# A change to a kernel

A Trainium2 kernel in raw Bass. Each change is traced through the code before it is run; then its result is given, and at the end why.

## The inputs

From the reference program:

~~~python
kernel_name = 'mk_adaln_d2_jaxref_r8_f68f57'
~~~

The reference program's inputs, by name, type and shape:

~~~text
L0_attn_hidden_states: float32 [2, 1024, 128]
L0_attn_Wq: float32 [1024, 128]
L0_attn_Wk: float32 [256, 128]
L0_attn_Wv: float32 [256, 128]
L0_attn_Wo: float32 [128, 1024]
L0_ffn_gate_w: float32 [32, 128]
L0_ffn_w1: float32 [32, 128, 96]
L0_ffn_w3: float32 [32, 128, 96]
L0_ffn_w2: float32 [32, 96, 128]
L0_ffn_e_bias: float32 [32]
L0_c: float32 [2, 128]
L0_wmod: float32 [128, 768]
L1_attn_W_q: float32 [128, 128]
L1_attn_b_q: float32 [128]
L1_attn_W_k: float32 [128, 128]
L1_attn_b_k: float32 [128]
L1_attn_W_v: float32 [128, 128]
L1_attn_b_v: float32 [128]
L1_attn_W_o: float32 [128, 128]
L1_attn_b_o: float32 [128]
L1_ffn_ln1_w: float32 [128]
L1_ffn_ln2_w: float32 [128]
L1_ffn_Wq: float32 [128, 128]
L1_ffn_bq: float32 [128]
L1_ffn_Wk: float32 [128, 32]
L1_ffn_bk: float32 [32]
L1_ffn_Wv: float32 [128, 32]
L1_ffn_bv: float32 [32]
L1_ffn_qn_w: float32 [8]
L1_ffn_kn_w: float32 [8]
L1_ffn_Wg: float32 [8, 8]
L1_ffn_bg: float32 [8]
L1_ffn_Wo: float32 [128, 128]
L1_ffn_bo: float32 [128]
L1_ffn_Wr: float32 [128, 8]
L1_ffn_br: float32 [8]
L1_ffn_W1: float32 [8, 128, 512]
L1_ffn_b1: float32 [8, 512]
L1_ffn_W2: float32 [8, 256, 128]
L1_ffn_b2: float32 [8, 128]
L1_c: float32 [2, 128]
L1_wmod: float32 [128, 768]
~~~

## The kernel

This version passes the check below. Parts that the changes do not touch are left out, as marked.

~~~python
from contextlib import ExitStack
import numpy as np
import concourse.bass as bass
from concourse import mybir
F32 = mybir.dt.float32
F32R = mybir.dt.float32r
BF16 = mybir.dt.bfloat16
U32 = mybir.dt.uint32
ALU = mybir.AluOpType
ACT = mybir.ActivationFunctionType
AX = mybir.AxisListType.X
P = 128
B, S, D = 2, 1024, 128
T = B * S
NT = T // P
NC = T // 512
TPB = S // P
CPB = S // 512
NH, NKV = 16, 4
REP = NH // NKV
MASKED = -1e30
LN_EPS, RMS_EPS = 1e-5, 1e-6
class Core:
    pass
def column(ap, n, inner):
    return ap.unsqueeze(2).broadcast_to((P, n, inner))
def max_jobs():
    jobs = []
    for qt in range(TPB):
        for ch in range(qt // 4 + 1):
            n = 512 // keys_in(qt, ch)
            jobs += [(qt, ch, h, n) for h in range(0, REP, n)]
    return jobs
def keys_in(qt, ch):
    return min((ch + 1) * 512, (qt + 1) * P) - ch * 512
def stage_load(nc, k, a):
    with ExitStack() as c:
        sem = lambda n: c.enter_context(nc.semaphore(n))
        sb = lambda n, s, d=F32: c.enter_context(nc.sbuf_tensor(n, s, d))
        loaded, silu_done, mod_done, chain, masks_ready = (sem("ld_loaded"), sem("ld_silu"), sem("ld_mod"),
                                                           sem("ld_chain"), sem("ld_masks"))
        cT = sb("cT", [P, 2, B])
        sig = sb("cT_sig", [P, 2, B])
        wmod = sb("wmod", [P, 2, 6 * D])
        masks = sb("masks_f32", [P, 2, P])
        halves = k.rB[:, 0:4 * P].rearrange("p (a n) -> p a n", a=4)
        tmp = sb("mod_tmp", [P, 3, 8])
        first = [
            (halves[:, :, :], a["halves"]), (cT[:, :, :], a["cT"]), (wmod[:, 0, :], a["wmod"][:, 0, :]), (k.ident[:, :], a["ident"]),
            (masks[:, :, :], a["masks"]), (wmod[:, 1, :], a["wmod"][:, 1, :]),
            (k.x[:, :, :], a["x"].rearrange("b (t p) d -> p (b t) d", p=P)), (k.wv0[:, :], a["wv0"]),
        ]
        later = [
            (k.dec[:, :], a["dec"]), (k.rope[:, :, :, :], a["rope"]),
            (k.iota[:, :], a["iota"]), (k.headmask[:, :], a["headmask"]), (k.headsel[:, :], a["headsel"]),
            (k.cols[:, :], a["cols"]), (k.rows[:, :], a["rows"].broadcast_to((P, k.rows.shape[1]))),
            (k.gate0[:, :], a["gate0"]), (k.lin_w[:, :], a["lin_w"]),
            (k.lin_wo[:, :], a["lin_wo"]), (k.ffn_w[:, :], a["ffn_w"]), (k.wg[:, :], a["wg"]),
            (k.wo1[:, :], a["wo1"]), (k.wr[:, :], a["wr"]), (k.b2[:, :], a["b2"]),
        ]
        k.n_params = len(later)
        with nc.Block() as block:
            @block.sync
            def _(sp):
                for dst, src in first:
# ... lines 66 to 71 stand in the diff
                nc.scalar.activation(sig[:, :, :], cT[:, :, :], ACT.Sigmoid).then_inc(silu_done, 1)
            @block.tensor
            def _(pe):
                pe.wait_ge(chain, 2)
                for layer in range(2):
                    for j in range(6):
                        last = nc.tensor.matmul(k.bank(layer)[:, 2 * j:2 * j + 2], wmod[:, layer, j * D:(j + 1) * D],
                                                cT[:, layer, :], start=True, stop=True)
                last.then_inc(mod_done, 1)
            @block.vector
            def _(dve):
                n = [0]
                def link(ins):
# ... lines 85 to 90 stand in the diff
                link(nc.vector.tensor_copy(k.ident_bf[:, :], k.ident[:, :]))
                nc.vector.memset(k.one_col[:, :], 1.0)
                nc.vector.memset(k.ones[:, :], 1.0)
                nc.vector.memset(k.eps[:, 0:1], LN_EPS)
                link(nc.vector.memset(k.eps[:, 1:2], RMS_EPS))
                link(nc.vector.tensor_copy(k.halves[:, :, :, :].rearrange("p a b n -> p (a b) n"), halves[:, :, :]))
                dve.wait_ge(mod_done, 1)
                for layer in range(2):
                    m = k.mod[:, layer, :, :].rearrange("p j b -> p (j b)")
                    ins = nc.vector.tensor_copy(m, k.bank(layer)[:, 0:12])
                link(ins)
                scales = k.mod[:, :, 1::3, :]
                link(nc.vector.tensor_scalar(scales, scales, 1.0, None, ALU.add))
                g = k.mod[:, :, 2::3, :]
                neg, big, sign = (tmp[:, i, :].rearrange("p (l j b) -> p l j b", l=2, j=2) for i in range(3))
                link(nc.vector.tensor_scalar(neg, g, -1.0, None, ALU.mult))
                link(nc.vector.tensor_tensor(big, g, neg, ALU.max))
                link(nc.vector.tensor_scalar(big, big, 0.25, None, ALU.max))
                link(nc.vector.tensor_scalar(sign, g, 0.0, 2.0, ALU.is_ge, ALU.mult))
                link(nc.vector.scalar_tensor_tensor(out=g, in0=sign, scalar=-1.0, in1=big,
                                                    op0=ALU.add, op1=ALU.mult))
def stage_ln(nc, k, name, dst, scale, shift, y=None, pre=None, tiles=None, rms=None):
    (chain, scaled, turned, added, spread, stds, ready, xn_dve, xn_act, back, out_full, tile_full, tile_taken,
     squared, r_std, r_ready) = k.ln_sems
    used = k.ln_used
    k.ln_used = Core()
    k.ln_used.all = used.all + NC
    k.ln_used.turns = used.turns + (NC if y is not None else 0)
    k.ln_used.tiles = used.tiles + (NT if tiles else 0)
    st, mv, std, rs, nb = k.ln_st, k.ln_mv, k.ln_std, k.ln_rs, k.ln_nb
    xn = k.tmp0
    sq = k.tmp1_flat
    width = tiles[1] if tiles else 0
    def chunk(ap, ch):
        return ap[:, ch * 512:(ch + 1) * 512]
# ... lines 126 to 131 stand in the diff
                if pre:
                    pe.wait_ge(scaled, ch + 1)
                for t in range(4 * ch, 4 * ch + 4):
                    ins = nc.tensor.transpose(k.bank(ch)[:, (t % 4) * P:(t % 4 + 1) * P],
                                              y[:, t * P:(t + 1) * P], k.ident[:, :])
                ins.then_inc(turned, 1)
            def turn_back(ch):
                pe.wait_ge(xn_dve, used.all + ch + 1)
                pe.wait_ge(xn_act, used.all + ch + 1)
                for t in range(4 * ch, 4 * ch + 4):
                    ins = nc.tensor.transpose(k.bank(4 + ch)[:, (t % 4) * P:(t % 4 + 1) * P], xn[:, t, :],
                                              k.ident[:, :])
                ins.then_inc(back, 1)
            def use(ch):
                w = tiles[0]
                if y is not None and ch == 0:
                    pe.wait_ge(added, used.turns + NC)
                pe.wait_ge(out_full, used.all + ch + 1)
                if rms:
                    pe.wait_ge(squared, ch + 1)
                for t in range(4 * ch, 4 * ch + 4):
                    if ch:
                        pe.wait_ge(tile_taken, used.tiles + t - 3)
                    if rms:
                        nc.tensor.matmul(k.bank(t % 4)[:, width:width + 1], sq[:, t * P:(t + 1) * P],
                                         k.one_col[:, :], start=True, stop=True)
                    nc.tensor.matmul(k.bank(t % 4)[:, 0:width], dst[:, t * P:(t + 1) * P], w,
                                     start=True, stop=True, skip_group_check=True).then_inc(tile_full, 1)
            if y is not None:
                for ch in range(NC):
                    turn(ch)
            for ch in range(NC):
                turn_back(ch)
                if tiles and ch:
                    use(ch - 1)
            if tiles:
                use(NC - 1)
        @block.vector
        def _(dve):
            n = [k.ln_links]
            def link(ins):
                n[0] += 1
                ins.then_inc(chain, 1)
                dve.wait_ge(chain, n[0])
            def measure(ch):
                t4 = four(ch)
                if y is not None:
                    dve.wait_ge(turned, used.turns + ch + 1)
                    src = k.bank(ch).rearrange("p (t d) -> p t d", t=4)
                    nc.vector.tensor_tensor(k.x[:, t4, :], src, k.x[:, t4, :], ALU.add).then_inc(added, 1)
                    dve.wait_ge(added, used.turns + ch + 1)
                for t in range(4 * ch, 4 * ch + 4):
                    ins = nc.vector.bn_stats(st[:, t, :], k.x[:, t, :])
                link(ins)
                for t in range(4 * ch, 4 * ch + 4):
                    ins = nc.vector.bn_aggr(mv[:, t, :], st[:, t, :])
                ins.then_inc(spread, 1)
            def centre(ch):
                t4 = four(ch)
                dve.wait_ge(stds, used.all + ch + 1)
                link(nc.vector.reciprocal(rs[:, t4], std[:, t4]))
                nc.vector.scalar_tensor_tensor(out=nb[:, t4], in0=mv[:, t4, 0], scalar=-1.0, in1=rs[:, t4],
                                               op0=ALU.mult, op1=ALU.mult).then_inc(ready, 1)
# ... lines 195 to 269 left out
def stage_attention64(nc, k, name, hT, wqk, wo, y):
    G = NKV * B
    hd = 64
    scale = float(hd) ** -0.5
# ... lines 274 to 300 left out
    with ExitStack() as c:
# ... lines 302 to 329 left out
        block = c.enter_context(nc.Block())
        @block.tensor
        def _(pe):
# ... lines 333 to 373 left out
            def scores(g, par, half, slot):
# ... lines 375 to 378 left out
                qA, qB, kH, kL = k.qA[par], k.qB[par], k.kH[par], k.kL[par]
                pe.wait_ge(p_full, NSLOT * g + slot + 1)
                region = score_banks(slot)
                for ch in range(kt // 4, CPB):
# ... lines 383 to 385 left out
                    ins = nc.tensor.matmul(region[:, lo:hi], kL[0:hd + 1, kt * P:(kt + 1) * P],
                                           qB[0:hd + 1, h, lo:hi], start=False, stop=True)
# ... lines 388 to 425 left out
        def _(dve):
            def consume(kind, i, n, par, group):
                bank = W(i_of(n))
                n = total(n)
                if kind == "proj":
                    dve.wait_ge(q_hi, NPROJ * group + i + 1)
                    u, ch = divmod(i, CPB)
                    cols = slice(ch * 512, (ch + 1) * 512)
                    if u == 0:
                        ins = nc.vector.tensor_tensor(k.kL[par][0:hd, cols], bank[0:hd, :],
                                                      k.kH[par][0:hd, cols].bitcast(F32), ALU.subtract)
                    else:
                        for i in range(2):
                            h = 2 * (u - 1) + i
                            ins = nc.vector.tensor_tensor(k.qA[par][hd:2 * hd, h, cols], bank[i * hd:(i + 1) * hd, :],
                                                          k.qA[par][0:hd, h, cols].bitcast(F32), ALU.subtract)
                elif kind == "max":
                    dve.wait_ge(w_full, n + 1)
                    qt, ch, h0, n_h = MAX[i]
                    out = k.mraw[:, ch, :].rearrange("p (h t) -> p h t", t=TPB)[:, h0:h0 + n_h, qt]
                    width = keys_in(qt, ch)
                    ins = nc.vector.tensor_reduce(out, bank[:, 0:n_h * width].rearrange("p (h w) -> p h w", w=width),
                                                  AX, ALU.max)
                else:
                    dve.wait_ge(w_full, n + 1)
                    ins = nc.vector.tensor_scalar(k.mT[0:16, i, :], bank[0:16, 0:P], -1.0, None, ALU.mult)
                ins.then_inc(w_free, 1)
                if kind == "max" and i == NMAX - 1:
                    dve.wait_ge(w_free, n + 3)
                    nc.vector.tensor_tensor(k.mmax[:, :], k.mraw[:, 0, :], k.mraw[:, 1, :],
                                            ALU.max).then_inc(m_ready, 1)
            def take_fin(i, n, b):
                dve.wait_ge(w_full, total(n) + 1)
                yc = y[:, b * S + i * 512:b * S + (i + 1) * 512]
                nc.vector.tensor_tensor(yc, W(i_of(n)), yc, ALU.add).then_inc(w_free, 1)
            def copy_out(g, h, ch):
                dve.wait_ge(pt_free, TPB * (REP * g + h) + 4 * (ch + 1) + PTR)
                dve.wait_ge(on_done, REP * g + h + 1)
                cols = slice(ch * 512, (ch + 1) * 512)
                nc.vector.tensor_copy(k.oU[0:65, h, cols], O[0:65, cols]).then_inc(oU_full, 1)
            def recips(g):
                dve.wait_ge(sum_ld, 16 * g)
                nc.vector.reciprocal(k.rs[:, :], k.sm[:, :]).then_inc(rec_done, 1)
            def normalise(g, h):
                if h == 0:
                    dve.wait_ge(rec_ld, 16 * g)
                o = k.oN[(h % 2) * hd:(h % 2 + 1) * hd, h // 2, :]
                nc.vector.tensor_tensor(o, k.oU[0:hd, h, :], k.rB[0:hd, h * S:(h + 1) * S], ALU.mult)\
                    .then_inc(on_done, 1)
            def step(g, par, half, half1, prep, fin_):
                jobs = plan(prep, fin_)
                for slot in range(NSLOT):
                    if fin_ and slot == 0:
                        recips(g)
                    if fin_ and slot % TPB == NORM_SLOT:
                        normalise(g, slot // TPB)
                    for kind, i, n in jobs[slot]:
                        if kind == "fin":
                            take_fin(i, (base(g), n), 1 - par)
                        else:
                            consume(kind, i, (base(g), n), 1 - par, g + 1)
                    if slot % TPB >= TPB - CPB:
                        copy_out(g, slot // TPB, slot % TPB - (TPB - CPB))
            dve.sem_inc(w_free, 2)
            dve.sem_inc(oU_full, CPB)
# ... lines 491 to 498 stand in the diff
            recips(G)
            for h in range(REP):
                normalise(G, h)
            for i in range(NFIN):
                take_fin(i, (base(G - 1), NFIN + i), 1)
        @block.scalar
        def _(act):
            def round_high(i, n, par, group):
                if i == 0 and not (isinstance(group, int) and group == 0):
                    act.wait_ge(pt_free, heads(REP * (group - 1)))
                act.wait_ge(w_full, total(n) + 1)
                u, ch = divmod(i, CPB)
                cols = slice(ch * 512, (ch + 1) * 512)
                if u == 0:
                    ins = nc.scalar.copy(k.kH[par][:, cols], W(i_of(n)))
                else:
                    for i in range(2):
                        ins = nc.scalar.copy(k.qA[par][0:hd, 2 * (u - 1) + i, cols], W(i_of(n))[i * hd:(i + 1) * hd, :])
                ins.then_inc(q_hi, 1)
            def step(g, par, half, half1, prep, fin_):
                jobs = plan(prep, fin_)
                for slot in range(NSLOT):
                    kt = slot % TPB
                    act.wait_ge(s_full, NSLOT * g + slot + 1)
                    act.wait_ge(pt_free, NSLOT * g + slot + 1)
                    nc.scalar.activation(k.PT[:, slot % PTR, kt * P:S], score_banks(slot)[:, kt * P:S], ACT.Exp,
                                         scale=scale).then_inc(p_full, 1)
                    for kind, i, n in jobs[slot]:
                        if kind == "proj":
                            round_high(i, (base(g), n), 1 - par, g + 1)
            act.sem_inc(p_full, 2)
            act.sem_inc(pt_free, PTR)
            for kind, i, n in sum(plan(True, False), []):
                if kind == "proj":
                    round_high(i, (0, n), 0, 0)
            steps(act, step)
        @block.gpsimd
        def _(pool):
            def prep_v(group):
                kv, par = divmod(group, B)
                if group >= 2:
                    pool.wait_ge(pt_free, heads(REP * (group - 1)))
                nc.gpsimd.tensor_copy(k.Vg[par][:, :, 0:hd], k.V[:, par * TPB:(par + 1) * TPB,
                                                                kv * hd:(kv + 1) * hd]).then_inc(v_done, 1)
            for p in range(2):
                nc.gpsimd.memset(k.Vg[p][:, :, 64:65], 1.0)
            prep_v(0)
            for g in range(G):
                for slot in range(NSLOT):
                    kt = slot % TPB
                    pool.wait_ge(p_full, NSLOT * g + slot + 3)
                    tile = k.PT[:, slot % PTR, kt * P:(kt + 1) * P]
                    nc.gpsimd.affine_select(tile, tile, [[1, P]], ALU.is_ge, 0.0, base=0,
                                            channel_multiplier=-1).then_inc(masked, 1)
                    if slot == 2 and g + 1 < G:
                        prep_v(g + 1)
        @block.sync
        def _(sp):
            def load(group):
                kv, par = divmod(group, B)
                if group >= 2:
                    sp.wait_ge(q_hi, NPROJ * (group - 1))
                sp.dma_start(k.wqk[:, par, :], wqk[kv]).then_inc(in_ld[par], 16)
            def copy_q(group):
                sp.wait_ge(q_hi, NPROJ * (group + 1))
                sp.dma_start(k.qB[group % 2][0:hd, :, :].bitcast(F32), k.qA[group % 2][0:hd, :, :].bitcast(F32))\
                    .then_inc(qb_ld[group % 2], 16)
            def rows(group, last):
                row = k.qB[group % 2][hd:hd + 1, :, :].bitcast(F32).rearrange("o h q -> o (h q)")
# ... lines 568 to 577 left out
            def spread(g):
# ... lines 579 to 582 left out
                sp.dma_start(k.rB[0:hd, :], rec_dram.broadcast_to((hd, REP * S))).then_inc(rec_ld, 16)
# ... lines 584 to 605 left out
def stage_attention8(nc, k, name, q_dram, k_dram, o_dram, oT):
    G = NKV * B
    hd = D // NH
    scale = float(hd) ** -0.5
    TERMS = 4 * hd
# ... lines 611 to 657 left out
    with ExitStack() as c:
# ... lines 659 to 670 left out
        kZero = [k.kL[0][:, :], k.kL[1][:, :], k.qA[1][:, 2, :]]
# ... lines 672 to 680 left out
        with nc.Block() as block:
# ... lines 682 to 807 left out
            def _(act):
                def copy_out(n):
                    g, (qc, kt) = n // NU, UNITS[n % NU]
                    act.wait_ge(pv_done, n + 1)
                    if qc == 0 and g > 1:
                        act.wait_ge(on_done, g - 1)
                    nc.scalar.copy(oU[g % 2][:, qc * 512:(qc + 1) * 512], k.bank(O_BANK)).then_inc(o_copied, 1)
                for n in range(STEPS + LAG):
                    if n < STEPS:
                        lo = unit_lo(n)
                        if n >= RING:
                            act.wait_ge(pv_done, n - RING + 1)
                        for at, (i, hs) in enumerate(score_jobs(n)):
                            s = first_score[n] + at
                            act.wait_ge(s_full, s + 1)
                            dst = probs(n)[:, hs[0]:hs[-1] + 1:2, lo:512]
                            src = score_bank(s)[:, 0:len(hs) * (512 - lo)].rearrange("p (a q) -> p a q", a=len(hs))
                            nc.scalar.activation(dst, src, ACT.Exp, scale=scale).then_inc(p_done, 1)
                    if n >= LAG and (n - LAG) % NU in (3, NU - 1):
                        copy_out(n - LAG)
            @block.gpsimd
            def _(pool):
                nc.gpsimd.memset(k.qA[1][:, :, :].bitcast(F32), 0.0).then_inc(cleared, 1)
                pool.wait_ge(cleared, 1)
                for at in (TERMS, 64 + TERMS):
                    ins = nc.gpsimd.memset(kOne[2][at:at + 1, :].bitcast(F32), 1.0)
                ins.then_inc(cleared, 1)
                for n in range(STEPS):
                    if on_diagonal(n):
                        lo = unit_lo(n)
                        pool.wait_ge(p_done, first_score[n + 1])
                        tile = probs(n)[:, :, lo:lo + P]
                        nc.gpsimd.affine_select(tile, tile, [[0, REP], [1, P]], ALU.is_ge, 0.0, base=0,
                                                channel_multiplier=-1).then_inc(masked, 1)
            @block.sync
            def _(sp):
# ... lines 844 to 865 left out
                def gather_sums(g):
                    sp.wait_ge(o_copied, 2 * g + 2)
                    for h in range(REP):
                        row = CT * h + hd
# ... lines 870 to 878 left out
                def store(g):
                    kv, b = divmod(g, B)
                    sp.wait_ge(on_done, g + 1)
                    for h in range(REP):
                        sp.dma_start(o_dram[kv * REP + h, :, b * S:(b + 1) * S],
                                     k.oN8[CT * h:CT * h + hd, :]).then_inc(o_st, 16)
# ... lines 885 to 910 left out
def stage_combine(nc, k, name, E, logits, comb_dram, gated, e_bias):
    with ExitStack() as c:
# ... lines 913 to 921 left out
        at = sb("at", [P, NT, 8], U32)
# ... lines 923 to 925 left out
        with nc.Block() as block:
            if gated:
                @block.scalar
                def _(act):
                    nc.scalar.activation(score[:, :, :], logits[:, :, :], ACT.Sigmoid).then_inc(scored, 1)
# ... lines 931 to 966 left out
            def _(pe):
                pe.wait_ge(weights, 1)
                for t in range(NT):
                    ins = nc.tensor.transpose(k.bank(t // 4)[0:E, (t % 4) * P:(t % 4 + 1) * P], comb[:, t, :],
                                              k.ident[:, :])
                    if t % 4 == 3:
                        ins.then_inc(turned, 1)
            @block.sync
            def _(sp):
                sp.wait_ge(copied, NC)
                rows = comb_dram.rearrange("(e r) t -> e r t", r=copies)
                for r in range(copies):
                    sp.dma_start(rows[:, r, :], k.cT[0:E, :]).then_inc(stored, 16)
                sp.wait_ge(stored, 16 * copies)
def stage_experts(nc, k, name, E, M, MT, hT, wa, wb, wd, bias, comb_dram, b2, finish, prepare=None):
    with ExitStack() as c:
# ... lines 983 to 999 left out
        NLD = 16 * (parts + (bias is not None))
# ... lines 1001 to 1008 left out
        ACTF = ACT.Silu if bias is None else ACT.Sigmoid
# ... lines 1010 to 1021 left out
        with nc.Block() as block:
            @block.sync
            def _(sp):
                def one(x, e):
                    return x[bass.ds(e, 1)].rearrange("o p n -> (o p) n")
                def load_up(e, par):
                    sp.dma_start(wUp[:, par, 0:MT * M], one(wa, e)).then_inc(ld_up[par], 16)
                    sp.dma_start(wUp[:, par, MT * M:UP], one(wb, e)).then_inc(ld_up[par], 16)
                def load_down(e, par):
                    sp.dma_start(wD[0:M, par, :], one(wd, e)).then_inc(ld_dn[par], 16)
                def load(e, par):
                    for q in range(parts):
                        sp.dma_start(k.cb[q * M // parts:(q + 1) * M // parts, par, :],
                                     comb_dram[bass.ds(parts * e + q, 1), :].broadcast_to((M // parts, T)))\
                            .then_inc(ld[par], 16)
                    if bias is not None:
                        sp.dma_start(bi[:, par, :], one(bias, e)).then_inc(ld[par], 16)
                for e in range(2):
                    load_up(e, e)
                    load_down(e, e)
                load(0, 0)
                load(1, 1)
                with sp.Fori(1, E // 2) as j:
                    for par in range(2):
                        sp.wait_ge(w_low, 2 * (2 * j + par - 1))
                        load_up(2 * j + par, par)
                        load_down(2 * j + par, par)
                        sp.wait_ge(f_full, JOBS * (2 * j + par - 1))
                        load(2 * j + par, par)
            @block.tensor
            def _(pe):
# ... lines 1053 to 1064 left out
                def down(e, par, i):
# ... lines 1066 to 1069 left out
                    opens = b2 is None and isinstance(e, int) and e == 0 and m == 0
# ... lines 1071 to 1076 left out
                if b2 is not None:
# ... lines 1078 to 1096 left out
            def _(act):
# ... lines 1098 to 1112 left out
                def expert(e, par, half, first=False, last=False):
                    if bias is not None:
                        act.wait_ge(ld[par], NLD * (half + 1))
                    for i in range(JOBS):
# ... lines 1117 to 1123 left out
                        if bias is None:
# ... lines 1125 to 1133 left out
                if b2 is None:
# ... lines 1135 to 1138 left out
            def _(pool):
                def low(n, out, whole, high):
                    pool.wait_ge(w_high, n + 1)
                    pool.sem_inc(passed, 1)
                    nc.gpsimd.tensor_tensor(out, whole, high.bitcast(F32), ALU.subtract).then_inc(w_low, 1)
                if b2 is not None:
                    for ch in range(NC):
                        prepare(pool, ch).then_inc(prepared, 1)
                with pool.Fori(0, E // 2) as j:
                    for par in range(2):
                        low(4 * j + 2 * par, wL[par], wUp[:, par, :], wH[par])
                        low(4 * j + 2 * par + 1, dL[par], wD[0:M, par, :], dH[par])
            @block.vector
            def _(dve):
# ... lines 1153 to 1163 left out
                def expert(e, par, half, first=False, last=False):
                    dve.wait_ge(ld[par], NLD * (half + 1))
                    for i in range(JOBS):
# ... lines 1167 to 1172 left out
                        if bias is None:
# ... lines 1174 to 1184 left out
                if b2 is not None:
# ... lines 1186 to 1189 left out
def stage_linear(nc, k, hT, y):
    with ExitStack() as c:
# ... lines 1192 to 1205 left out
        with nc.Block() as block:
# ... lines 1207 to 1247 left out
            def _(act):
                for t in range(NT):
                    act.wait_ge(taken, t + 1)
                    nc.scalar.activation(qkv[:, t, 0:2 * D], qkv[:, t, 0:2 * D], ACT.Relu,
                                         scale=k.dec[:, t % TPB:t % TPB + 1]).then_inc(decayed, 1)
                for ch in range(NC):
                    act.wait_ge(q_turned, ch + 1)
                    nc.scalar.copy(qT[:, ch * 512:(ch + 1) * 512], k.bank(4 + ch)).then_inc(qT_ready, 1)
                for t in range(NT):
                    act.wait_ge(den_done, t + 1)
                    nc.scalar.copy(o[:, t, :], k.bank(t % 4)[:, 0:D]).then_inc(o_copied, 1)
                for ch in range(NC):
                    act.wait_ge(o_turned, ch + 1)
                    nc.scalar.copy(oT[:, ch * 512:(ch + 1) * 512], k.bank(4 + ch)).then_inc(oT_ready, 1)
            @block.vector
            def _(dve):
                nc.vector.memset(qkv[:, :, 3 * D:3 * D + 1], 1.0).then_inc(ones, 1)
                for t in range(NT):
                    dve.wait_ge(proj, t + 1)
                    nc.vector.tensor_tensor(qkv[:, t, 0:3 * D], k.bank(t % 2)[:, 0:3 * D], k.row("lin_b"),
                                            ALU.add).then_inc(taken, 1)
                for b in range(B):
                    dve.wait_ge(kv_full, b + 1)
                    nc.vector.tensor_tensor(KV[:, b, 0:D], k.bank(2 + b)[:, 0:D], k.headmask[:, :], ALU.mult)
                    nc.vector.tensor_scalar(KV[:, b, D:D + NH], k.headsel[:, :], k.bank(2 + b)[:, D:D + 1], None,
                                            ALU.mult).then_inc(kv_ready, 1)
                for b in range(B):
                    for t in range(b * TPB, (b + 1) * TPB):
                        dve.wait_ge(out_full, t + 1)
                        nc.vector.tensor_scalar(den[:, t, :], k.bank(t % 4)[:, D:D + NH], RMS_EPS, None, ALU.add)\
                            .then_inc(den_done, 1)
                    tiles = slice(b * TPB, (b + 1) * TPB)
                    dve.wait_ge(den_done, (b + 1) * TPB)
                    nc.vector.reciprocal(rden[:, tiles, :], den[:, tiles, :]).then_inc(rec_done, 1)
                    dve.wait_ge(rec_done, b + 1)
                    dve.wait_ge(o_copied, (b + 1) * TPB)
                    ov = o[:, tiles, :].rearrange("p t (h e) -> p (t h) e", h=NH)
                    r = rden[:, tiles, :].rearrange("p t h -> p (t h)")
                    nc.vector.tensor_tensor(ov, ov, column(r, TPB * NH, D // NH), ALU.mult).then_inc(o_ready, 1)
                for ch in range(NC):
                    dve.wait_ge(y_full, ch + 1)
                    nc.vector.tensor_scalar(y[:, ch * 512:(ch + 1) * 512], k.bank(ch), k.col("lin_bo"),
                                            k.mod_col(1, 2, ch // CPB), ALU.add, ALU.mult)
def stage_rope(nc, k, qkv, q_dram, k_dram):
    HQK = NH + NKV
    hd = D // NH
    with ExitStack() as c:
# ... lines 1295 to 1305 left out
        with nc.Block() as block:
            @block.vector
            def _(dve):
# ... lines 1309 to 1313 left out
                for b in range(B):
                    x = qkv[:, tiles(b), 0:HQK * hd].rearrange("p t (h e) -> p t h e", h=HQK)
                    o = r[:, tiles(b), :].rearrange("p t (h e) -> p t h e", h=HQK)
                    s = sq[:, tiles(b), :].rearrange("p t (h e) -> p t h e", h=HQK)
                    cos, sin = (k.rope[:, i, :, :].unsqueeze(2).broadcast_to((P, TPB, HQK, hd // 2)) for i in range(2))
                    lo, hi = slice(0, hd // 2), slice(hd // 2, hd)
# ... lines 1320 to 1326 left out
                for b in range(B):
# ... lines 1328 to 1330 left out
                    nc.vector.tensor_scalar(ms[:, 0, heads(b)], ms[:, 0, heads(b)], 1.0 / hd, RMS_EPS, ALU.mult,
                                            ALU.add).then_inc(var_ready, 1)
                for b in range(B):
# ... lines 1334 to 1336 left out
                    nc.vector.tensor_tensor(rv, rv, column(ms[:, 2, heads(b)], TPB * HQK, hd),
# ... lines 1338 to 1349 left out
            def _(act):
                nc.scalar.copy(k.VP[:, :, :, 0:hd], qkv[:, :, HQK * hd:].rearrange("p t (v e) -> p t v e", v=NKV))
                for b in range(B):
                    act.wait_ge(rotated, b + 1)
                    nc.scalar.activation(sq[:, tiles(b), :], r[:, tiles(b), :], ACT.Square).then_inc(sq_ready, 1)
                for b in range(B):
                    act.wait_ge(var_ready, b + 1)
                    nc.scalar.activation(ms[:, 1, heads(b)], ms[:, 0, heads(b)], ACT.Sqrt).then_inc(std_ready, 1)
                for ch in range(NC):
                    cols = slice(ch * 512, (ch + 1) * 512)
                    act.wait_ge(turned, ch + 1)
                    nc.scalar.activation(qh[:, cols], k.bank(ch), ACT.Copy, scale=k.col("q_w")).then_inc(high, 1)
                    nc.scalar.activation(kh[:, cols], k.bank(4 + ch)[0:32, :], ACT.Copy,
                                         scale=k.col("k_w")[0:32, :]).then_inc(high, 1)
            @block.tensor
            def _(pe):
                for t in range(NT):
                    if t % TPB == 0:
                        pe.wait_ge(ready, t // TPB + 1)
                    cols = slice((t % 4) * P, (t % 4 + 1) * P)
                    nc.tensor.transpose(k.bank(t // 4)[:, cols], r[:, t, 0:D], k.ident[:, :])
                    ins = nc.tensor.transpose(k.bank(4 + t // 4)[0:32, cols], r[:, t, D:D + 32], k.ident[:, :])
                    if t % 4 == 3:
                        ins.then_inc(turned, 1)
            @block.gpsimd
            def _(pool):
                nc.gpsimd.memset(k.VP[:, :, :, hd:hd + 1], 1.0)
                nc.gpsimd.memset(k.VP[:, :, :, hd + 1:], 0.0).then_inc(padded, 1)
                pool.wait_ge(padded, 1)
                nc.gpsimd.memset(k.qA[0][:, :, :].bitcast(F32), 0.0)
                for stack in (k.kL[0], k.kL[1], k.kH[0], k.kH[1]):
                    ins = nc.gpsimd.memset(stack[:, :].bitcast(F32), 0.0)
                ins.then_inc(padded, 1)
                pool.wait_ge(padded, 2)
                for at in (4 * hd, 64 + 4 * hd):
                    for p in range(2):
                        nc.gpsimd.memset(k.kH[p][at:at + 1, :].bitcast(F32), 1.0)
            @block.sync
            def _(sp):
                for b in range(B):
                    sp.wait_ge(low, 2 * CPB * (b + 1))
                    for part in range(2):
                        cols = slice(part * T + b * S, part * T + (b + 1) * S)
                        for copy in range(2):
                            at = (2 * part + copy) * hd
                            sp.dma_start(k_dram[:, at:at + hd, b * S:(b + 1) * S],
                                         kh[:, cols].bitcast(F32)).then_inc(stored, 16)
                            at = (2 * copy + part) * hd
                            sp.dma_start(q_dram[:, at:at + hd, b * S:(b + 1) * S],
                                         qh[:, cols].bitcast(F32)).then_inc(stored, 16)
                sp.wait_ge(stored, 16 * 8 * B)
def stage_gate(nc, k, hT, oT, h2T, ln, w, bias, logits):
    g = sq = k.tmp1_flat
    E = logits.shape[2]
    with ExitStack() as c:
# ... lines 1405 to 1412 left out
        with nc.Block() as block:
# ... lines 1414 to 1448 left out
            def _(act):
                for ch in range(NC):
                    act.wait_ge(gate_full, ch + 1)
                    nc.scalar.activation(chunk(g, ch), k.bank(ch), ACT.Sigmoid, bias=k.col("bg")).then_inc(gated, 1)
                for ch in range(NC):
                    act.wait_ge(updated, ch + 1)
                    nc.scalar.activation(chunk(sq, ch), chunk(hT, ch), ACT.Square).then_inc(squared, 1)
                    act.wait_ge(sums_full, ch + 1)
                    nc.scalar.activation(k.rms_std[:, 4 * ch:4 * ch + 4], by_tile(ch)[:, :, E], ACT.Sqrt,
                                         bias=k.eps[:, 1:2], scale=1.0 / D).then_inc(r_std, 1)
# ... lines 1459 to 1501 left out
def stage_finish(nc, k, y, out):
    with ExitStack() as c:
# ... lines 1504 to 1506 left out
        with nc.Block() as block:
            @block.tensor
            def _(pe):
                for t in range(NT):
                    ins = nc.tensor.transpose(k.bank(t // 4)[:, (t % 4) * P:(t % 4 + 1) * P],
                                              y[:, t * P:(t + 1) * P], k.ident[:, :])
                    if t % 4 == 3:
                        ins.then_inc(turned, 1)
            @block.vector
            def _(dve):
                for ch in range(NC):
                    dve.wait_ge(turned, used.turns + ch + 1)
                    t4 = slice(4 * ch, 4 * ch + 4)
                    nc.vector.tensor_tensor(k.x[:, t4, :], k.bank(ch).rearrange("p (t d) -> p t d", t=4),
                                            k.x[:, t4, :], ALU.add).then_inc(added, 1)
            @block.sync
            def _(sp):
                for ch in range(NC):
                    t4 = slice(4 * ch, 4 * ch + 4)
                    sp.wait_ge(added, used.turns + ch + 1)
                    sp.dma_start(rows[:, t4, :], k.x[:, t4, :]).then_inc(stored, 16)
                sp.wait_ge(stored, 16 * NC)
COLS = ["lin_bo", "bg", "ffn_bo", "ln1", "ln2", "q_w", "k_w"]
ROWS = [("e_bias", 32), ("lin_b", 3 * D), ("ffn_b", 192), ("br", 8)]
def program(nc, a, out):
    k = Core()
    with ExitStack() as c:
# ... lines 1534 to 1543 left out
        k.kL = [sb(f"kL{p}", [P, S], F32R) for p in range(2)]
# ... lines 1545 to 1565 left out
        k.tmp0 = k.tmp0_flat.rearrange("p (t d) -> p t d", t=NT)
        k.tmp1_flat = k.rB[:, T:2 * T]
        k.tmp1 = k.tmp1_flat.rearrange("p (t d) -> p t d", t=NT)
        k.rope_out = oUf[:, 0:NT * 160].rearrange("p (t n) -> p t n", t=NT)
        k.rope_sq = k.rB[:, 0:NT * 160].rearrange("p (t n) -> p t n", t=NT)
        k.wqk = sb("wqk", [P, 2, 3 * P])
        k.woG = sb("woG", [P, 2, D])
        k.mraw = sb("mraw", [P, 2, REP * TPB])
        k.mmax = sb("mmax", [P, REP * TPB])
        k.mT = sb("mT", [16, 2, P], F32R)
        k.sm = sb("sm", [P, REP * S // P])
        k.rs = sb("rs", [P, REP * S // P])
        k.ident = sb("ident", [P, P])
        k.ident_bf = sb("ident_bf", [P, P], BF16)
        k.masks = sb("masks", [P, 2, P], BF16)
        k.halves = sb("halves", [P, 2, 2, P], BF16)
        k.mod = sb("mod", [P, 2, 6, B])
        k.dec = sb("dec", [P, TPB])
        k.rope = sb("rope", [P, 2, TPB, 4])
        k.iota = sb("iota", [P, 32])
        k.headmask = sb("headmask", [P, D])
        k.headsel = sb("headsel", [P, NH])
        k.cols = sb("cols", [P, len(COLS)])
        k.rows = sb("rows", [P, sum(n for _, n in ROWS)])
        k.one_col = sb("one_col", [P, 1])
        k.ones = sb("ones", [P, P])
        k.eps = sb("eps", [P, 2])
        k.ln_st = sb("ln_st", [P, NT, 6])
        k.ln_mv = sb("ln_mv", [P, NT, 2])
        k.ln_std, k.ln_rs, k.ln_nb, k.rms_std, k.rms_r = (
            sb(n, [P, NT]) for n in ("ln_std", "ln_rs", "ln_nb", "rms_std", "rms_r"))
        k.wv0 = sb("wv0", [P, 256])
        k.gate0 = sb("gate0", [P, 32])
        k.lin_w = sb("lin_w", [P, 3 * D])
        k.lin_wo = sb("lin_wo", [P, D])
        k.ffn_w = sb("ffn_w", [P, 192])
        k.wg = sb("wg", [P, D])
        k.wo1 = sb("wo1", [P, D])
        k.wr = sb("wr", [P, 8])
        k.b2 = sb("b2", [8, D])
        k.logits = sb("logits", [P, NT, 32])
        starts = {}
        at = 0
        for nme, w in ROWS:
            starts[nme] = (at, w)
            at += w
        k.row = lambda nme: k.rows[:, starts[nme][0]:starts[nme][0] + starts[nme][1]]
        k.col = lambda nme: k.cols[:, COLS.index(nme):COLS.index(nme) + 1]
        k.mod_col = lambda layer, j, b: k.mod[:, layer, j, b:b + 1]
        dram = lambda n, s: nc.dram_tensor(n, s, F32, kind="Internal").ap()
        comb0, comb1 = dram("comb0", (96, T)), dram("comb1", (8, T))
        q_dram, k_dram = dram("q_split", (NH, 32, T)), dram("k_split", (NKV, 32, T))
        o_dram = dram("o_heads", (NH, 8, T))
        k.ln_sems = [c.enter_context(nc.semaphore("ln_" + n)) for n in (
            "chain", "scaled", "turned", "added", "spread", "stds", "ready", "xn_dve", "xn_act", "back", "out",
            "tile_full", "tile_taken", "squared", "r_std", "r_ready")]
        k.ln_used = Core()
        k.ln_used.all = k.ln_used.turns = k.ln_used.tiles = k.ln_links = 0
        k.params_ld = c.enter_context(nc.semaphore("params_ld"))
        stage_load(nc, k, a)
        m0 = lambda j: (lambda b: k.mod_col(0, j, b))
        m1 = lambda j: (lambda b: k.mod_col(1, j, b))
# ... lines 1628 to 1640 stand in the diff
            return nc.scalar.activation(yc, yc, ACT.Identity, scale=k.mod_col(0, 2, ch // CPB))
        def store_logits(E, bias):
            def store(dve, t, bank):
                o = k.logits[:, t, 0:E]
                if bias is None:
                    return nc.vector.tensor_copy(o, bank)
                return nc.vector.tensor_tensor(o, bank, bias, ALU.add)
            return store
        stage_ln(nc, k, "n1", k.hT, m0(4), m0(3), k.y, scale_y, (k.gate0[:, :], 32, store_logits(32, None)))
        stage_combine(nc, k, "c0", 32, k.logits, comb0, True, k.row("e_bias"))
        def finish0(act, ch, acc):
            nc.scalar.activation(k.y[:, ch * 512:(ch + 1) * 512], acc, ACT.Identity, scale=k.mod_col(0, 5, ch // CPB))
        stage_experts(nc, k, "e0", 24, P, 1, k.hT, a["w1"], a["w3"], a["w2"], None, comb0, None, finish0)
        stage_ln(nc, k, "n2", k.hT, m1(1), m1(0), k.y)
        stage_linear(nc, k, k.hT, k.y)
        def store_qkv(dve, t, bank):
            return nc.vector.scalar_tensor_tensor(out=ffn_qkv[:, t, :], in0=bank, scalar=k.rms_r[:, t:t + 1],
                                                  in1=k.row("ffn_b"), op0=ALU.mult, op1=ALU.add)
        stage_ln(nc, k, "n3", k.hT, m1(4), m1(3), k.y, None, (k.ffn_w[:, :], 192, store_qkv), rms=k.col("ln1"))
        stage_rope(nc, k, ffn_qkv, q_dram, k_dram)
        stage_attention8(nc, k, "a1", q_dram, k_dram, o_dram, k.tmp0_flat)
        h2T = k.rB_flat
        stage_gate(nc, k, k.hT, k.tmp0_flat, h2T, k.col("ln2"), k.wr[:, :], k.row("br"), k.logits[:, :, 0:8])
        stage_combine(nc, k, "c1", 8, k.logits[:, :, 0:8], comb1, False, None)
        def prepare1(pool, ch):
            hc = k.hT[:, ch * 512:(ch + 1) * 512]
            return nc.gpsimd.tensor_scalar(hc, hc, k.mod_col(1, 5, ch // CPB), None, ALU.mult)
        def finish1(dve, ch, acc):
            cols = slice(ch * 512, (ch + 1) * 512)
            nc.vector.scalar_tensor_tensor(out=k.y[:, cols], in0=acc, scalar=k.mod_col(1, 5, ch // CPB),
                                           in1=k.hT[:, cols], op0=ALU.mult, op1=ALU.add)
        stage_experts(nc, k, "e1", 8, P, 2, h2T, a["W1a"], a["W1b"], a["W2"], a["b1"], comb1, k.b2, finish1, prepare1)
        stage_finish(nc, k, k.y, out)
def constants():
    f = np.float32
    i = np.arange(P)
    hd = D // NH
    masks = np.zeros((P, 2, P), f)
    masks[:, 0, :] = np.where(i[:, None] > i[None, :], MASKED, 0.0)
    masks[:, 1, :] = np.where(i[None, :] > i[:, None], MASKED, 0.0)
    pos = np.arange(S, dtype=f)
    halves = np.zeros((P, 2, 2, P), f)
    for part in range(2):
        rows = slice(part * 64, (part + 1) * 64)
        halves[:, 0, part, :] = np.tile(np.eye(P, dtype=f)[rows], (2, 1))
        halves[:, 1, part, :] = np.tile(masks[rows, 1, :], (2, 1))
    dec = np.exp(-pos / f(S)).astype(f).reshape(TPB, P).T
    inv = (1.0 / f(10000.0) ** (np.arange(0, hd, 2, dtype=f) / f(hd))).astype(f)
    ang = (pos[:, None] * inv[None, :]).astype(f)
    rope = np.stack([np.cos(ang), np.sin(ang)]).astype(f).reshape(2, TPB, P, hd // 2).transpose(2, 0, 1, 3)
    head = i // hd
    return {
        "ident": np.eye(P, dtype=f), "masks": masks, "halves": halves.reshape(P, 4, P), "dec": dec, "rope": rope,
        "iota": np.tile(np.arange(32, dtype=f), (P, 1)),
        "headmask": (head[:, None] == head[None, :]).astype(f),
        "headsel": (head[:, None] == np.arange(NH)[None, :]).astype(f),
    }
def packed(w):
    return w.transpose(1, 0, 2).reshape(D, 24, P).transpose(1, 0, 2)
def layout(inp):
    g = {n: np.asarray(v) for n, v in inp.items()}
    t = lambda n: g[n].T
# ... lines 1703 to 1745 left out
~~~

## The check

Each version is built for the chip and then run in the instruction-level simulator with its race detector on. The run must end, and the outputs must be finite and agree with the reference within bounds. A version can fail by a data race, a semaphore race, a deadlock, NaN or inf, wrong values, a read of memory that it has not written, or a refusal by the build. The simulator fills memory that was never written with NaN and refuses most reads of bytes that still belong to an earlier tile.

## Change 1, to the kernel above

~~~diff
--- before.py
+++ after.py
@@ -66,6 +66,9 @@
                     sp.dma_start(dst, src).then_inc(loaded, 16)
                 for dst, src in later:
                     sp.dma_start(dst, src).then_inc(k.params_ld, 16)
+            @block.gpsimd
+            def _(pool):
+                nc.gpsimd.memset(k.y[:, :], 0.0)
             @block.scalar
             def _(act):
                 act.wait_ge(loaded, 16 * len(first))
@@ -85,6 +88,8 @@
                     n[0] += 1
                     ins.then_inc(chain, 1)
                     dve.wait_ge(chain, n[0])
+                for p in range(2):
+                    nc.vector.memset(k.kL[p][64:65, :].bitcast(F32), 1.0)
                 dve.wait_ge(silu_done, 1)
                 link(nc.vector.tensor_copy(k.masks[:, :, :], masks[:, :, :]))
                 link(nc.vector.tensor_tensor(cT[:, :, :], cT[:, :, :], sig[:, :, :], ALU.mult))
@@ -126,6 +131,10 @@
     def four(ch):
         return slice(4 * ch, 4 * ch + 4)
     with nc.Block() as block:
+        if y is None:
+            @block.sync
+            def _(sp):
+                sp.wait_ge(k.params_ld, 16 * k.n_params)
         @block.tensor
         def _(pe):
             def turn(ch):
@@ -491,8 +500,6 @@
             dve.sem_inc(on_done, REP)
             nc.vector.memset(k.mraw[:, :, :], MASKED).then_inc(m_set, 1)
             dve.wait_ge(m_set, 1)
-            for p in range(2):
-                nc.vector.memset(k.kL[p][hd:hd + 1, :].bitcast(F32), 1.0)
             for kind, i, n in sum(plan(True, False), []):
                 consume(kind, i, (0, n), 0, 0)
             steps(dve, step)
@@ -1628,13 +1635,6 @@
         def store_v(dve, t, bank):
             return nc.vector.tensor_copy(k.V[:, t, :], bank)
         stage_ln(nc, k, "n0", k.hT, m0(1), m0(0), tiles=(k.wv0[:, :], 256, store_v))
-        with nc.Block() as block:
-            @block.gpsimd
-            def _(pool):
-                nc.gpsimd.memset(k.y[:, :], 0.0)
-            @block.sync
-            def _(sp):
-                sp.wait_ge(k.params_ld, 16 * k.n_params)
         stage_attention64(nc, k, "a0", k.hT, a["wqk0"], a["wo0"], k.y)
         def scale_y(act, ch):
             yc = k.y[:, ch * 512:(ch + 1) * 512]
~~~

### Trace

1. The hunks in order.
 - `stage_load` gains a `@block.gpsimd` with `nc.gpsimd.memset(k.y[:, :], 0.0)`.
 - Its vector function gains two unlinked memsets of `k.kL[p][64:65, :]`, before `dve.wait_ge(silu_done, 1)`.
 - `stage_ln` gains, only for `y is None`, a sync function waiting for `k.params_ld` at `16 * k.n_params`.
 - `stage_attention64` loses the `kL` memsets.
 - `program` loses the block with the `k.y` memset and the params wait.

2. The `k.y` memset. Its first trip is now beside the initial loads. Do those loads touch `y`? The `first` list writes `halves` (a view of `k.rB`), `cT`, `wmod`, `ident`, `masks`, `k.x` and `wv0`. `take_fin` adds into `y` while `normalise` reads `k.rB`, `k.oU` and writes `k.oN`, so `y` must be disjoint from these. The memset has SBUF output only, legal on GPSIMD.

3. Does anything overwrite `y` between load and attention? Stage n0 has `y=None`, so it has no turns. It writes `k.x`, `k.tmp0`, `k.hT`, the `ln_*` statistics and, through `store_v`, `k.V`. The definitions of `k.y` and `k.tmp0_flat` are in left-out lines. Their separation is not printed, although n1 takes `y` and `xn = k.tmp0` as two distinct operands. Nothing printed places one on the other, so this stays a residual risk.

4. Does the memset have an order before `take_fin` and the final PE matmuls? It carries no increment in either version. Formerly its block end was the order against `nc.vector.tensor_tensor(yc, W(i_of(n)), yc, ALU.add)`; now the end of the load block plus the end of the n0 block stand between. The order is at least as strong.

5. The `kL` memsets. `k.kL = [sb(f"kL{p}", [P, S], F32R) ...]` are separate allocations, live for the whole program, and are in existence before `stage_load` is called. Each write is partition 64, 1024 columns of 1.0, viewed as F32: the same operand as the removed `hd:hd + 1` with `hd = 64`. Vector may write SBUF at that start.

6. Who else writes partition 64 of `kL` before its read? In the projection, `k.kL[par][0:hd, cols]` covers partitions 0 to 63 only. `round_high` writes all partitions, but of `kH[par]`. The first read is `kL[0:hd + 1, kt * P:(kt + 1) * P]`, rows 0 to 64. For g=0 it reads kL[0], for g=1 kL[1], and for g=7 kL[1] again; row 64 is never rewritten in printed code, so one fill serves all eight groups. Later `stage_rope` clears all of both stacks, after attention. The row is 1.0 at every score.

7. Do the unlinked memsets disturb `chain`? `n[0]` stays 0 through them. The first `link` raises chain to 1 (masks), the second to 2 (cT product). `pe.wait_ge(chain, 2)` still means cT is ready. The neighbours read `masks` and `cT`, not `kL`, so no same-engine read-after-write appears. The Trainium skill warns of a Vector hang when one instruction has two SBUF inputs in different quadrants; a memset has no input. Completion towards TensorE is covered by the intervening block ends, as for `k.one_col`.

8. In attention, the removed memsets followed `dve.wait_ge(m_set, 1)`. The `mraw` memset, its `then_inc(m_set, 1)` and that wait all remain. No counted increment went with the removed lines.

9. The params wait. `later` has dec, rope, iota, headmask, headsel, cols, rows, gate0, lin_w, lin_wo, ffn_w, wg, wo1, wr, b2: 15 entries, target 240. Each adds 16, total 240, so the wait is met only when all are complete. The Trainium skill says only the full count shows that DMA data has landed, which this is. The call order is n0 (y absent), n1, n2, n3 (each passes `k.y`), so the wait is emitted once, before any printed use.

10. Does n0 itself need a late parameter? It uses `k.wv0` and `k.ident`, both in `first`, `k.mod` and `k.eps` from the vector engine; `rms` is None. `gate0` is first used in n1. Nothing in n0 is a source for the DMAs, so the SP wait closes no cycle.

11. Is a function for the same engine declared twice? The load stage shows sync, scalar, tensor and vector, so gpsimd is new. The left-out part of `stage_ln` cannot be inspected for a second sync.

12. Forecast: no certain or possible fault was met. The riskiest access is the early `k.y` zero, closed by the load block's end and by n0 writing no `y`; the early `kL` row closes on the `0:hd` bound of the subtraction. The version should complete with correct values.

Verdict before the run: it passes the check (chance of passing: 92 in 100).

### Result

The version passed the check. It also gave the right result on a Trainium2 chip.

## Why change 1 passed

A near version failed with a data race:

~~~text
RaceCondition: Serialization hazard (Pool instruction with Q7 core 4 writing SBUF partitions 64-79 then Pool instruction with Q7 core 0 writing SBUF partitions 64-79): the earlier instruction is Pool instruction #5 and engine Pool is only synchronized with Pool instructions through #4 when the current instruction issues; two Q7 cores both reading, or both writing, the same 16 SBUF partitions at the same time can corrupt data and hang the Pool engine (seen on trn2 hardware). Make the Pool engine wait for the earlier instruction's completion before it issues the current one.
Earlier instruction:
I-77 :  PL Memset out=[dt.float32@y_set:[[2048, 128], [1, 2048]]] mode=Const constant=0 
[cut]
~~~

From that version to this one:

~~~diff
--- before.py
+++ after.py
@@ -70,6 +70,4 @@
             def _(pool):
                 nc.gpsimd.memset(k.y[:, :], 0.0)
-                for p in range(2):
-                    nc.gpsimd.memset(k.kL[p][64:65, :].bitcast(F32), 1.0)
             @block.scalar
             def _(act):
@@ -91,4 +89,6 @@
                     ins.then_inc(chain, 1)
                     dve.wait_ge(chain, n[0])
+                for p in range(2):
+                    nc.vector.memset(k.kL[p][64:65, :].bitcast(F32), 1.0)
                 dve.wait_ge(silu_done, 1)
                 link(nc.vector.tensor_copy(k.masks[:, :, :], masks[:, :, :]))
~~~

The case turns on which engine fills row 64 of `kL` beside the Pool clear of `y`. The deciding rule comes from the message: Pool's Q7 cores count from the operand's start partition, and two cores both reading, or both writing, the same 16 partitions need a completion wait or an explicit drain between their instructions.

In the near version, `nc.gpsimd.memset(k.y[:, :], 0.0)` starts at partition 0, so core 4 writes partitions 64-79. The next Pool instructions, `nc.gpsimd.memset(k.kL[p][64:65, :]...)`, start at 64, so core 0 serves that group. The buffers are disjoint, but the cores share partitions and no wait separates them. The message names the `y_set` memset as the earlier instruction; the later one is cut, and is likely the first `kL` fill.

Here `nc.vector.memset(k.kL[p][64:65, :].bitcast(F32), 1.0)` is on the vector engine, and the `y` memset is the only Pool instruction printed in that block. The ones survive because the projection writes only `k.kL[par][0:hd, cols]`, and block ends stand before the read `kL[0:hd + 1, ...]`. The parameter wait moved into n0's block, before the first printed use, `gate0` in n1.

The trace in hindsight. The forecast was right. Steps 5 to 7 carry the `kL` move, and steps 9 and 10 the wait: 15 loads, target 240. The placement of the `kL` fill on the vector engine was accepted without the Q7 core hazard; step 11 notes only that "gpsimd is new". Step 3 is false in "It writes `k.x`": in n0 `y` is None, and the printed write to `k.x` stands under `if y is not None`, so n0 only reads it there. Step 3 rested on the unseen definition of `k.y`, and step 11 on left-out lines of `stage_ln`; the pass settles both for the simulator.

To carry over. When a small fill at a nonzero start partition is moved next to another Pool instruction, map each one's Q7 cores from its own start partition and look for a completion wait between them, even if the buffers are disjoint.
